# A change to a kernel

A Trainium2 kernel in raw Bass. Each change is traced through the code before it is run; then its result is given, and at the end why.

## The inputs

From the reference program:

~~~python
kernel_name = 'mk_macaron_d1_jaxref_r8_ab15b7'
~~~

The reference program's inputs, by name, type and shape:

~~~text
L0_attn_x: float32 [32, 256, 128]
L0_attn_Wqkv: float32 [384, 128]
L0_attn_bqkv: float32 [384]
L0_attn_Wout: float32 [128, 128]
L0_attn_bout: float32 [128]
L0_attn_proj: float32 [16, 8, 64]
L0_ffn_W1: float32 [128, 512]
L0_ffn_b1: float32 [512]
L0_ffn_W2: float32 [512, 128]
L0_ffn_b2: float32 [128]
L0_ffn_ln_gamma: float32 [128]
L0_ffn_ln_beta: float32 [128]
L0_ffn_Wr: float32 [128, 8]
L0_ffn_br: float32 [8]
~~~

## The kernel

This version passes the check below. Parts that the changes do not touch are left out, as marked.

~~~python
import math
from contextlib import ExitStack
import concourse.bass as bass
from concourse import mybir
F32 = mybir.dt.float32
F16 = mybir.dt.float16
F32R = mybir.dt.float32r
I32 = mybir.dt.int32
ALU = mybir.AluOpType
ACT = mybir.ActivationFunctionType
AX_X = mybir.AxisListType.X
P = 128
EPS = 1e-5
DELTA = 1e-6
LOG2E = math.log2(math.e)
SCALE, SPARSITY = 0.8, 0.1
class Steps:
    def __init__(self, eng, sem, before):
        self.eng, self.sem, self.before, self.n = eng, sem, before, 0
    def __call__(self, ins):
        self.n += 1
        ins.then_inc(self.sem, 1)
        self.eng.wait_ge(self.sem, self.before + self.n)
def changed(n):
    return max(1, int(n * SPARSITY / 2))
def macaron_kernel(nc, x_in, Wqkv, bqkv, Wout, bout, proj, W1, b1, W2, b2, gamma, beta, Wr, br, out):
    B, S, C = x_in.shape
    H, D, M = proj.shape
    FF = W1.shape[1]
    E = Wr.shape[1]
    G = B * S // P
    SUB = 4
    T = SUB * P
    NT = G // SUB
    NSEQ = T // S
    FC = FF // P
    K2 = 2 * FC
    PAIRS = H // 2
    HG = 4
    GROUPS = H // HG
    SETS = GROUPS // 2
    COPIES = P // (HG * D)
    PLACES = 2 * SETS
    VW = 32
    VROW = 2 * (2 * HG * VW + VW // 2)
    AW = S + P
    assert C == P and H * D == P and S == 2 * P and 2 * M == P and NSEQ == 2 and FC == 4
    x_dram = x_in.rearrange("b (g p) c -> p (b g) c", p=P)
    out_dram = out.rearrange("b (g p) c -> p (b g) c", p=P)
    with ExitStack() as ctx:
# ... lines 51 to 54 left out
        def sem(name):
            return ctx.enter_context(nc.semaphore(name))
        x = sb("x_all", [P, G, C])
        ident = sb("ident", [P, P])
        causal = sb("causal", [P, P])
        w1 = [sb("w1_clean", [P, FC, P]), sb("w1_perturbed", [P, FC, P])]
        w2 = [sb("w2_clean", [P, FC, P]), sb("w2_perturbed", [P, FC, P])]
        b1c = [sb("b1_clean", [P, FC]), sb("b1_perturbed", [P, FC])]
        b2c = [sb("b2_clean", [P, 1]), sb("b2_perturbed", [P, 1])]
        wqkv_sb = sb("wqkv_sb", [P, 3, C])
        wout_sb = sb("wout_sb", [P, C])
        bqk_sb = sb("bqk_sb", [P, 2])
        proj_copies = sb("proj_copies", [P, H * M])
        wr_sb = sb("wr_sb", [P, E])
        gamma_sb = sb("gamma_sb", [P, 1])
        beta_sb = sb("beta_sb", [P, 1])
        bv_rows = sb("bv_rows", [P, C])
        bv_wide = sb("bv_wide", [P, SUB, C])
        bout_rows = sb("bout_rows", [P, C])
        br_rows = sb("br_rows", [P, E])
        wv_t = sb("wv_t", [P, C])
        wout_t = sb("wout_t", [P, C])
        wout_p = sb("wout_p", [P, C])
        wqk_t = sb("wqk_t", [P, 2, C])
        wqk_h = sb("wqk_h", [P, 2, C], F32R)
# ... lines 80 to 83 left out
        wr_g = sb("wr_g", [P, VW])
        beta_wide = sb("beta_wide", [P, P])
        wr_l = sb("wr_l", [P, E])
        logit_b = sb("logit_b", [P, E])
        BITS = 31
        mag = [sb("abs_w1", [P, FF]), sb("abs_w2", [P, FF])]
        ab1 = sb("abs_b1", [P, FC])
        ab2 = sb("abs_b2", [P, 1])
        ab1_row = sb("abs_b1_row", [P, FF])
        ab2_row = sb("abs_b2_row", [P, C])
        below = [sb(f"below{g}", [P, 2, FF], F16) for g in range(2)]
        scaled = [sb("scaled_w1", [P, FF]), sb("scaled_w2", [P, FF])]
# ... lines 96 to 100 left out
        found = [sb(f"found{g}", [P, 2], I32) for g in range(2)]
        trial = [sb(f"trial{g}", [P, 2], I32) for g in range(2)]
# ... lines 103 to 105 left out
        bits = sb("bits", [P, BITS], I32)
        bits_f = sb("bits_f", [P, BITS])
# ... lines 108 to 112 left out
        var_eps = sb("var_eps", [P, SUB])
        eps_tile = sb("eps_tile", [P, SUB])
        spare = sb("spare", [P, 1])
        gelu_warm = sb("gelu_warm", [P, 1])
# ... lines 117 to 121 left out
        xnTh = sb("xnTh", [P, T], F32R)
# ... lines 123 to 125 left out
        delta_rows = sb("delta_rows", [P, P])
        delta_col = sb("delta_col", [P, 1])
        v_aug = [sb(f"v_aug{i}", [P, SUB, VROW]) for i in range(2)]
# ... lines 129 to 132 left out
        two = sb("two", [P, SUB, E])
# ... lines 134 to 138 left out
        etot = sb("etot", [P, SUB])
# ... lines 140 to 156 left out
        bk = [bank(f"bank{i}") for i in range(8)]
        X_BANK = bk[7]
        CNT_BANK = [bk[4], bk[5]]
        TOT = 4
        TOK_BANK = bk[2]
# ... lines 162 to 164 left out
        L_BANK = bk[6]
        DIAG_BANK = [[bk[2], bk[3]], [bk[0], bk[1]]]
        CROSS_BANK = [bk[4], bk[5]]
        Q_BANK, KEY_BANK = [bk[0], bk[4]], [bk[1], bk[5]]
        JOB_BANK = bk[2]
        PY_BANK, PTOK_BANK = bk[3], bk[6]
        C_BANK = bk[6]
        w1_loaded = sem("w1_loaded")
# ... lines 173 to 178 stand in the diff
        x_loaded = sem("x_loaded")
        proj_zeroed = sem("proj_zeroed")
        const_step = sem("const_step")
        const_ready = sem("const_ready")
        setup_step = sem("setup_step")
        setup_psum = sem("setup_psum")
        setup_copied = sem("setup_copied")
        search_step = sem("search_step")
# ... lines 187 to 190 left out
        b_loaded = sem("b_loaded")
        bits_ready = sem("bits_ready")
        logit_b_psum = sem("logit_b_psum")
        logit_b_copied = sem("logit_b_copied")
# ... lines 195 to 201 left out
        xnT_psum = sem("xnT_psum")
        xnT_ready = sem("xnT_ready")
        xnTh_step = sem("xnTh_step")
# ... lines 205 to 225 left out
        bias_step = sem("bias_step")
        scaled_ready = sem("scaled_ready")
# ... lines 228 to 257 left out
        newton_step = sem("newton_step")
        den_step = sem("den_step")
        ctxn_ready = sem("ctxn_ready")
        attn_psum = sem("attn_psum")
# ... lines 262 to 282 stand in the diff
                    lo = c * HG * D + j * D
                    sp.dma_start(proj_copies[lo:lo + D, :].rearrange("d (g j m) -> d g j m", j=HG, m=M)[:, :, j, :],
                                 proj.rearrange("(g j) d m -> d g j m", j=HG)[:, :, j, :]).then_inc(proj_loaded, 16)
            sp.wait_ge(setup_copied, 2)
            for g in range(GROUPS):
                for j in range(HG):
                    row = j * VW + (g % 2) * 2 * D + g // 2
                    sp.dma_start(wout_p[row:row + 2 * D - 1:2, :],
                                 wout_t[(g * HG + j) * D:(g * HG + j + 1) * D, :]).then_inc(wout_placed, 16)
            def stack(i, g, first=False):
                if g == 0:
                    sp.wait_ge(qk_low_ready, 2 * (i + 1))
                if not first:
                    sp.wait_ge(feat_psum, 2 * PAIRS * (i - 1) + 4 * (g + 1))
                for c in range(COPIES):
                    sp.dma_start(qk_stack[c * HG * D:(c + 1) * HG * D, :, g, :].bitcast(F32),
                                 qk_part[c % 2][g * HG * D:(g + 1) * HG * D, :, :].bitcast(F32)).then_inc(stacked[g], 16)
            def place(i):
                sp.wait_ge(ctxT_ready, SETS * (i + 1))
                for o in range(SETS):
                    sp.dma_start(den[o:P:2, :], ctxT[o][1:P:2, :]).then_inc(placed, 16)
                    sp.dma_start(ctxv[o:P:2, :], ctxT[o][0:P:2, :]).then_inc(placed, 16)
# ... lines 305 to 316 left out
            with sp.Fori(0, NT) as i:
                sp.wait_ge(y_added, 2 * (i + NT) + 3)
                sp.dma_start(out_dram[:, bass.ds(i * SUB, SUB), :], x[:, bass.ds(i * SUB, SUB), :]).then_inc(stored, 16)
            sp.wait_ge(stored, 16 * NT)
        @block.scalar
# ... lines 322 to 339 stand in the diff
            def ffn_body(t, n, first=False):
                for k in range(K2):
                    e, c = divmod(k, FC)
                    if k == 6:
                        xnT_copy(n + 1)
# ... lines 345 to 349 left out
                    nc.scalar.activation(hid[k % 4][:, :], H_BANK[k % 3][:, :], ACT.Gelu_apprx_tanh,
                                         bias=b1c[e][:, c:c + 1]).then_inc(hid_ready, 1)
                    if k == 1:
                        act.wait_ge(logT_psum, t + 1)
                        nc.scalar.copy(logT[:, :], L_BANK[:, 0:P]).then_inc(logT_ready, 1)
                    if k == 5:
                        act.wait_ge(hid_used, K2 * t + FC)
                        nc.scalar.activation(yT[0][:, :], Y_BANK[0][:, :], ACT.Identity,
                                             bias=b2c[0][:, 0:1]).then_inc(y_ready, 1)
                act.wait_ge(hid_used, K2 * (t + 1))
                nc.scalar.activation(yT[1][:, :], Y_BANK[1][:, :], ACT.Identity,
                                     bias=b2c[1][:, 0:1]).then_inc(y_ready, 1)
            def cnt_copy(b, g):
                act.wait_ge(cnt_psum, 2 * b + g + 1)
                nc.scalar.copy(cnt[g][:, :], CNT_BANK[g][:, 0:2]).then_inc(cnt_ready, 1)
            def ytok_keep(t):
                act.wait_ge(ytok_psum, t + 1)
                nc.scalar.copy(ytok_all[:, bass.ds(t, 1), :, :], TOK_BANK[:, :]).then_inc(ytok_kept, 1)
            def gelu(e, q, k):
                act.wait_ge(hid_psum, q + k + 1)
                if e == 1 or not isinstance(q, int):
                    act.wait_ge(hid_used, q + k - 3)
                nc.scalar.activation(hid[k][:, :], H_BANK[k % (3 if e else 2)][:, :], ACT.Gelu_apprx_tanh,
# ... lines 373 to 379 stand in the diff
                    cnt_copy(2 * t + 1, 0)
                if not first:
                    ytok_keep(t - 1)
                gelu(0, FC * t, 2)
                act.wait_ge(z_psum, t + 1)
                nc.scalar.copy(z_all[:, bass.ds(t * SUB, SUB), :],
                               L_BANK[:, P:2 * P].rearrange("p (g w) -> p g w", g=SUB)[:, :, 0:E]).then_inc(z_raw_ready, 1)
                if not last:
                    cnt_copy(2 * t + 1, 1)
                gelu(0, FC * t, 3)
                if not last:
                    cnt_copy(2 * t + 2, 0)
                    act.wait_ge(xnT_kept, t + 1)
                    xnT_copy(t + 1)
                    nc.scalar.copy(xnTh[:, :], X_BANK[:, :]).then_inc(xnTh_step, 1)
                    cnt_copy(2 * t + 2, 1)
                act.wait_ge(hid_used, FC * (t + 1))
                nc.scalar.activation(yT[0][:, :], Y_BANK[0][:, :], ACT.Identity, bias=b2c[0][:, 0:1]).then_inc(y_ready, 1)
            def perturbed_body(t, before_last=False, last=False):
                for k in range(FC):
                    gelu(1, FC * (t + NT), k)
                    if before_last and k == 2:
# ... lines 402 to 408 stand in the diff
                act.wait_ge(hid_used, FC * (t + NT + 1))
                nc.scalar.activation(yT[1][:, :], PY_BANK[:, :], ACT.Identity, bias=b2c[1][:, 0:1]).then_inc(y_ready, 1)
                if before_last:
                    qk_high(0, 1, CROSS_BANK[0])
            def features(i, g, first):
                for y in range(2):
                    for a, (src, dst) in enumerate(((Q_BANK, qf), (KEY_BANK, kf))):
# ... lines 416 to 420 left out
                        nc.scalar.activation(dst[2 * (g % 2) + y][:, :], src[y][:, :], ACT.Relu).then_inc(feat_ready, 1)
# ... lines 422 to 428 left out
            def qk_high(i, a, src=X_BANK):
                act.wait_ge(qk_psum, 2 * i + a + 1)
                if not (isinstance(i, int) and i == 0):
                    for g in range(GROUPS):
                        act.wait_ge(stacked[g], 16 * COPIES * i)
                nc.scalar.activation(qk_part[0][:, a, :], src[:, :], ACT.Identity,
                                     bias=bqk_sb[:, a:a + 1]).then_inc(qk_high_ready, 1)
# ... lines 436 to 443 left out
            def attn_body(i, first=False, second=False, last=False):
                for g in range(GROUPS):
# ... lines 446 to 451 left out
                    if g < 2 and not last:
                        qk_high(i + 1, g)
                    cross_copied(i, g, first)
                    if g == 0 and not first:
# ... lines 456 to 474 stand in the diff
            clean_body(NT - 1, False, True)
            ytok_keep(NT - 1)
            act.wait_ge(b_ready, 1)
            with act.Fori(0, NT - 2) as i:
# ... lines 479 to 485 left out
            with act.Fori(2, NT - 1) as i:
                attn_body(i)
            attn_body(NT - 1, last=True)
            ffn_body(NT, 2 * NT, True)
            with act.Fori(1, NT) as i:
# ... lines 491 to 531 stand in the diff
                step(nc.gpsimd.tensor_tensor(var_eps[:, :], mv[:, :, 1], eps_tile[:, :], ALU.add))
                nc.gpsimd.tensor_tensor(rstd[:, :], var_eps[:, :], minus_half[:, :], ALU.pow).then_inc(rstd_ready, 1)
            def second_norm(t, n, dst):
                pool.wait_ge(rstd_ready, n + 1)
                step = Steps(pool, ratio_step, 3 * t)
                step(nc.gpsimd.tensor_tensor(ratio[:, :], mv[:, :, 1], rstd[:, :], ALU.mult))
                step(nc.gpsimd.tensor_tensor(ratio[:, :], ratio[:, :], rstd[:, :], ALU.mult))
                step(nc.gpsimd.tensor_tensor(ratio[:, :], ratio[:, :], eps_tile[:, :], ALU.add))
                nc.gpsimd.tensor_tensor(dst, ratio[:, :], minus_half[:, :], ALU.pow).then_inc(rstd2_ready, 1)
            def ffn_body(t, n):
# ... lines 542 to 544 left out
                nc.gpsimd.tensor_tensor(ez[:, :, :], two[:, :, :], z[:, :, :], ALU.pow).then_inc(ez_ready, 1)
            def bout_add(i):
                xt = x[:, bass.ds(i * SUB, SUB), :]
                nc.gpsimd.tensor_tensor(xt, xt, bout_rows[:, :].unsqueeze(1).to_broadcast([P, SUB, C]),
                                        ALU.add).then_inc(bout_added, 1)
            def attn_body(i):
                pool.wait_ge(xn_ready, i + NT + 2)
                bout_add(i)
# ... lines 553 to 566 stand in the diff
            def clean_body(t):
# ... lines 568 to 576 stand in the diff
            with pool.Fori(3, 5) as i:
                clean_body(i)
            pool.wait_ge(proj_loaded, 16 * N_PROJ)
            nc.gpsimd.tensor_copy(proj_parts[:, :], proj_copies[:, :]).then_inc(proj_rounded, 1)
            with pool.Fori(5, 7) as i:
                clean_body(i)
# ... lines 583 to 590 left out
            pool.wait_ge(setup_copied, 4)
# ... lines 592 to 597 left out
            pool.wait_ge(bias_step, 4 + 2 * (FC + 1))
# ... lines 599 to 623 left out
            with pool.Fori(0, NT) as i:
                ffn_body(i + NT, i + 2 * NT)
        @block.vector
        def _(dve):
            V = nc.vector
            setup = Steps(dve, setup_step, 0)
            flat = "p c f -> p (c f)"
            def magnitude(dst, src):
# ... lines 632 to 639 stand in the diff
                    last = V.tensor_scalar(below[g][:, col, :], mag[g][:, :], trial[g][:, col:col + 1].bitcast(F32),
                                           None, ALU.is_lt)
                last.then_inc(mask_ready, 1)
            def accept(g, b, before):
                dve.wait_ge(tot_ready, before + 1)
                return V.tensor_scalar(keep[g][:, :], CNT_BANK[g][:, TOT:TOT + 2], 0.0, bits_f[:, bass.ds(b, 1)],
                                       ALU.is_le, ALU.mult)
# ... lines 647 to 654 left out
            def stats(n, tile):
                for g in range(SUB):
                    stats_part(g, tile)
                stats_end(n)
            def rank_biases(chunks):
                for c in chunks:
                    if c >= 2:
                        dve.wait_ge(bias_step, 4 + 2 * (c - 1))
                    one, every = (ab1[:, c:c + 1], ab1_row) if c < FC else (ab2[:, 0:1], ab2_row)
# ... lines 664 to 675 stand in the diff
            def propose(b, g):
                dve.wait_ge(search_step, 6 * (b - 1) + 3 * g + 3)
                V.scalar_tensor_tensor(out=trial[g][:, :], in0=keep[g][:, :], scalar=bits[:, bass.ds(b, 1)],
                                       in1=found[g][:, :], op0=ALU.bitwise_or, op1=ALU.bitwise_or).then_inc(search_step, 1)
            def test(b, g):
                dve.wait_ge(search_step, 6 * (b - 1) + 3 * g + 4)
                compare(g)
                V.tensor_tensor(found[g][:, :], found[g][:, :], keep[g][:, :], ALU.bitwise_or).then_inc(search_step, 1)
# ... lines 684 to 691 left out
            def normalise(n, tile):
                dve.wait_ge(rstd_ready, n + 1)
                for g in range(SUB):
                    last = normalise_part(g, tile)
                last.then_inc(xn_ready, 1)
            def split(high, low, src, step, count, split_ready):
                V.tensor_copy(high[:, :], src).then_inc(step, 1)
                dve.wait_ge(step, count)
                V.tensor_tensor(low[:, :], src, high[:, :].bitcast(F32), ALU.subtract).then_inc(split_ready, 1)
            def split_xnT(n, high=xnTh, low=xnTl):
                dve.wait_ge(xnT_ready, n + 1)
# ... lines 703 to 720 left out
            def clean_body(t):
                decide(2 * t + 1, 0)
                dve.wait_ge(rstd2_ready, t + 1)
                stats_part(0, t + 1)
                propose(2 * t + 1, 0)
                stats_part(1, t + 1)
                test(2 * t + 1, 0)
                stats_part(2, t + 1)
                stats_part(3, t + 1)
                stats_end(t + 1)
                decide(2 * t + 1, 1)
                propose(2 * t + 1, 1)
                test(2 * t + 1, 1)
                dve.wait_ge(xnT_psum, t + 1)
                decide(2 * t + 2, 0)
                dve.wait_ge(rstd_ready, t + 2)
                normalise_part(0, t + 1)
                propose(2 * t + 2, 0)
                normalise_part(1, t + 1)
                test(2 * t + 2, 0)
                decide(2 * t + 2, 1)
                normalise_part(2, t + 1)
                propose(2 * t + 2, 1)
                normalise_part(3, t + 1).then_inc(xn_ready, 1)
                test(2 * t + 2, 1)
                low_part(t + 1)
            def low_part(n):
                dve.wait_ge(xnTh_step, n + 1)
                V.tensor_tensor(xnTl[:, :], xnT[:, :], xnTh[:, :].bitcast(F32), ALU.subtract).then_inc(xnT_split, 1)
# ... lines 750 to 824 left out
            def diag_masked(i, g, first):
                for b in range(NSEQ):
                    for e in range(2):
                        dve.wait_ge(diag_psum, 4 * (GROUPS * i + g) + 2 * b + e + 1)
                        if b == 0 and e == 0 and not (first and g < 2):
                            dve.wait_ge(aw_used, GROUPS * i + g - 1)
                        blocks = aw[g % 2][:, b, e, :, :].rearrange("p y (k t) -> p y k t", t=P)[:, :, 0:3:2, :]
                        V.tensor_tensor(blocks, DIAG_BANK[b][e][:, :].rearrange("p (y k t) -> p y k t", y=2, k=2),
                                        causal[:, :].unsqueeze(1).unsqueeze(1).to_broadcast([P, 2, 2, P]),
                                        ALU.mult).then_inc(diag_ready, 1)
            def ctx_guess(i, first=False):
# ... lines 836 to 841 left out
                V.tensor_scalar(rden[:, :], rden[:, :], GUESS, None, ALU.mult).then_inc(guess_ready, 1)
# ... lines 843 to 846 left out
            def ctx_multiplied(i, n, first=False):
# ... lines 848 to 850 left out
                V.tensor_tensor(ctxnT[:, :], ctxv[:, :], rden[:, :], ALU.mult).then_inc(ctxn_ready, 1)
            def attn_finished(i, tile, src=X_BANK):
# ... lines 853 to 855 left out
                V.tensor_tensor(xt, src[:, :].rearrange("p (s c) -> p s c", s=SUB), xt, ALU.add).then_inc(attn_added, 1)
            def qk_low(i, a, src=X_BANK):
                dve.wait_ge(qk_high_ready, 2 * i + a + 1)
                V.scalar_tensor_tensor(out=qk_part[1][:, a, :], in0=src[:, :], scalar=bqk_sb[:, a:a + 1],
                                       in1=qk_part[0][:, a, :].bitcast(F32), op0=ALU.add,
                                       op1=ALU.subtract).then_inc(qk_low_ready, 1)
            def values(i, par, src=JOB_BANK):
                dve.wait_ge(v_psum, i + 1)
                rows = v_aug[par][:, :, :].rearrange("p s (y w) -> p (s y) w", y=2)[:, :, 0:2 * HG * VW]
                rows = rows.rearrange("p r (h w) -> p r h w", w=VW)[:, :, :, 0:2 * D:2]
                V.tensor_tensor(rows, src[:, :].rearrange("p (r h d) -> p r h d", h=2 * HG, d=D),
                                bv_wide[:, :, :].rearrange("p s (y h d) -> p (s y) h d", y=2, d=D),
# ... lines 868 to 886 stand in the diff
                        dve.wait_ge(xnT_psum, i + NT + 2)
                        normalise(i + NT + 2, following)
                    if g == 2 and not first:
                        ctx_reciprocal(i - 1, (0, 1))
# ... lines 891 to 920 stand in the diff
            def perturb_matrix(g, w):
                step(V.tensor_scalar(tier[:, :], mag[g][:, :], found[g][:, 1:2].bitcast(F32), -2.0, ALU.is_ge, ALU.mult))
                step(V.scalar_tensor_tensor(out=tier[:, :], in0=mag[g][:, :], scalar=found[g][:, 0:1].bitcast(F32),
                                            in1=tier[:, :], op0=ALU.is_le, op1=ALU.add))
                step(V.scalar_tensor_tensor(out=tier[:, :], in0=tier[:, :], scalar=-1.0, in1=scaled[g][:, :],
                                            op0=ALU.max, op1=ALU.mult))
                step(V.tensor_tensor(w[1][:, :, :].rearrange(flat), w[0][:, :, :].rearrange(flat), tier[:, :], ALU.add))
            dve.wait_ge(scaled_ready, 2)
            perturb_matrix(0, w1)
            V.tensor_copy(w1h[1][:, :, :], w1[1][:, :, :]).then_inc(w1h_p_ready, 1)
            dve.wait_ge(w1h_p_ready, 1)
            V.tensor_tensor(w1l[1][:, :, :], w1[1][:, :, :], w1h[1][:, :, :].bitcast(F32), ALU.subtract).then_inc(weights_ready, 1)
# ... lines 933 to 958 left out
        def _(pe):
            mm = nc.tensor.matmul
            pe.wait_ge(const_ready, 1)
            def count(b, g):
                pe.wait_ge(mask_ready, 2 * b + g + 1)
                for col in range(2):
                    for c in range(FC):
                        last = mm(CNT_BANK[g][:, col:col + 1], below[g][:, col, c * P:(c + 1) * P],
                                  ones16[:, 0:1], start=(c == 0), stop=(c == FC - 1))
                last.then_inc(cnt_psum, 1)
            def total(b, g):
                pe.wait_ge(cnt_ready, 2 * b + g + 1)
                mm(CNT_BANK[g][:, TOT:TOT + 2], ones16[:, :], minus_most[:, g, :], start=True, stop=False)
                mm(CNT_BANK[g][:, TOT:TOT + 2], ones16[:, :], cnt[g][:, :], start=False, stop=True).then_inc(tot_ready, 1)
            def xn_transposed(n, dst=X_BANK):
# ... lines 974 to 976 left out
                last.then_inc(xnT_psum, 1)
# ... lines 978 to 988 left out
            def logits():
                for g in range(SUB):
                    last = mm(L_BANK[g * VW:(g + 1) * VW, 0:P], wr_g[:, :], xnT[:, g * P:(g + 1) * P], start=True,
                              stop=True, tile_position=(0, g * VW))
                last.then_inc(logT_psum, 1)
            def clean_transposed(t):
                pe.wait_ge(y_ready, t + 1)
# ... lines 996 to 1001 stand in the diff
                        pe.wait_ge(hid_ready, FC * t + k - 1)
                    mm3(H_BANK[k % 2][:, :], w1h[0][:, k, :], w1l[0][:, k, :]).then_inc(hid_psum, 1)
                def output(k):
                    pe.wait_ge(hid_ready, FC * t + k + 1)
# ... lines 1006 to 1012 stand in the diff
                if not first:
                    clean_transposed(t - 1)
                hidden(2)
                if not last:
                    total(2 * t + 1, 0)
                pe.wait_ge(logT_ready, t + 1)
                nc.tensor.transpose(L_BANK[:, P:2 * P], logT[:, :], ident[:, :]).then_inc(z_psum, 1)
                output(0)
                if not last:
                    count(2 * t + 1, 1)
                hidden(3)
                if not last:
                    total(2 * t + 1, 1)
                output(1)
                if not last:
                    count(2 * t + 2, 0)
                    xn_transposed(t + 1)
                    total(2 * t + 2, 0)
                output(2)
                if not last:
                    count(2 * t + 2, 1)
                output(3)
                if not last:
                    total(2 * t + 2, 1)
            def perturbed_body(t, first=False, before_last=False, last=False):
# ... lines 1038 to 1041 left out
                def output(k):
                    pe.wait_ge(hid_ready, FC * (t + NT) + k + 1)
                    mm(PY_BANK[:, :], w2[1][:, k, :], hid[k][:, :], start=(k == 0), stop=(k == FC - 1)).then_inc(hid_used, 1)
# ... lines 1045 to 1193 left out
            def attn_body(i, par, first=False, second=False, last=False):
                for g in range(GROUPS):
# ... lines 1196 to 1228 left out
                    if g == 3 and not last:
                        pe.wait_ge(xnT_ready, i + NT + 3)
                    scores(i, g, not (last and g == 3))
                    if g > 0:
                        context(i, g - 1, par, first)
# ... lines 1234 to 1254 stand in the diff
            clean_transposed(NT - 1)
            pe.wait_ge(weights_ready, 1)
            pe.wait_ge(ytok_kept, NT)
            pe.wait_ge(z_raw_ready, NT)
            perturbed_body(0, first=True)
            with pe.Fori(1, NT - 2) as i:
# ... lines 1261 to 1296 left out
~~~

## The check

Each version is built for the chip and then run in the instruction-level simulator with its race detector on. The run must end, and the outputs must be finite and agree with the reference within bounds. A version can fail by a data race, a semaphore race, a deadlock, NaN or inf, wrong values, a read of memory that it has not written, or a refusal by the build. The simulator fills memory that was never written with NaN and refuses most reads of bytes that still belong to an earlier tile. The race detector takes semaphore waits and drains, with what follows from them, as order. Queue order serves between TensorE's matmuls and transposes, except in the row-tile case below; on another engine it does not order a compute instruction's write after an earlier compute instruction's read, whatever the distance. It also counts as data races, when nothing orders them, two engines on one PSUM bank and 32-partition quadrant, reads included; two matmuls from different row tiles of one tiling mode into one bank and quadrant; and two Pool instructions in which different Q7 cores both read or both write the same 16 partitions, the cores being counted from each operand's start partition. A wait on an engine's compute instruction covers its earlier compute instructions. Most reads of SBUF or PSUM bytes last written under another tensor's name are refused, padding included.

## Change 1, to the kernel above

~~~diff
--- before.py
+++ after.py
@@ -173,6 +173,11 @@
         w2_loaded = sem("w2_loaded")
         w_loaded = sem("w_loaded")
         cols_loaded = sem("cols_loaded")
+        late_loaded = sem("late_loaded")
+        rows_loaded = sem("rows_loaded")
+        x2_loaded = sem("x2_loaded")
+        late_step = sem("late_step")
+        late_ready = sem("late_ready")
         proj_loaded = sem("proj_loaded")
         x0_loaded = sem("x0_loaded")
         x1_loaded = sem("x1_loaded")
@@ -262,21 +267,28 @@
         attn_added = sem("attn_added")
         bout_added = sem("bout_added")
         stored = sem("stored")
-        N_W, N_COLS, N_PROJ, N_B, N_X = 3, 7, COPIES * HG, FC + 3, 7
+        N_W, N_COLS, N_LATE, N_ROWS, N_PROJ, N_B, N_X = 2, 4, 4, 2, COPIES * HG, FC + 1, 7
         XL = (G - 2 * SUB) // N_X
         block = ctx.enter_context(nc.Block())
         @block.sync
         def _(sp):
+            column = lambda v: v.rearrange("(f a) -> f a", a=1)
+            row = lambda v, n: v.rearrange("(a c) -> a c", a=1).to_broadcast([P, n])
+            sp.dma_start(x[:, 0:SUB, :], x_dram[:, 0:SUB, :]).then_inc(x0_loaded, 16)
             sp.dma_start(w1[0][:, :, :], W1.rearrange("h (c f) -> h c f", c=FC)).then_inc(w1_loaded, 16)
             sp.dma_start(w2[0][:, :, :], W2.rearrange("(c f) h -> f c h", c=FC)).then_inc(w2_loaded, 16)
+            sp.dma_start(x[:, SUB:2 * SUB, :], x_dram[:, SUB:2 * SUB, :]).then_inc(x1_loaded, 16)
             sp.dma_start(wqkv_sb[:, :, :], Wqkv.rearrange("(a o) c -> o a c", a=3)).then_inc(w_loaded, 16)
             sp.dma_start(wout_sb[:, :], Wout).then_inc(w_loaded, 16)
-            sp.dma_start(wr_sb[:, :], Wr).then_inc(w_loaded, 16)
-            sp.dma_start(x[:, 0:SUB, :], x_dram[:, 0:SUB, :]).then_inc(x0_loaded, 16)
-            sp.dma_start(x[:, SUB:2 * SUB, :], x_dram[:, SUB:2 * SUB, :]).then_inc(x1_loaded, 16)
-            sp.wait_ge(cols_loaded, 16 * N_COLS)
-            for lo in range(2 * SUB, G, XL):
+            sp.dma_start(x[:, 2 * SUB:2 * SUB + XL, :], x_dram[:, 2 * SUB:2 * SUB + XL, :]).then_inc(x2_loaded, 16)
+            sp.dma_start(ab1_row[:, :], row(b1, FF)).then_inc(rows_loaded, 16)
+            sp.dma_start(ab2_row[:, :], row(b2, C)).then_inc(rows_loaded, 16)
+            for lo in range(2 * SUB + XL, G, XL):
                 sp.dma_start(x[:, lo:lo + XL, :], x_dram[:, lo:lo + XL, :]).then_inc(x_loaded, 16)
+            for a in range(2):
+                sp.dma_start(bqk_sb[:, a:a + 1], column(bqkv[a * C:(a + 1) * C])).then_inc(late_loaded, 16)
+            sp.dma_start(bv_rows[:, :], row(bqkv[2 * C:3 * C], C)).then_inc(late_loaded, 16)
+            sp.dma_start(bout_rows[:, :], row(bout, C)).then_inc(late_loaded, 16)
             sp.wait_ge(proj_zeroed, 1)
             for c in range(COPIES):
                 for j in range(HG):
@@ -322,18 +334,13 @@
         def _(act):
             column = lambda v: v.rearrange("(f a) -> f a", a=1)
             row = lambda v, n: v.rearrange("(a c) -> a c", a=1).to_broadcast([P, n])
+            act.dma_start(wr_sb[:, :], Wr).then_inc(cols_loaded, 16)
+            act.dma_start(gamma_sb[:, :], column(gamma)).then_inc(cols_loaded, 16)
+            act.dma_start(beta_sb[:, :], column(beta)).then_inc(cols_loaded, 16)
+            act.dma_start(br_rows[:, :], row(br, E)).then_inc(cols_loaded, 16)
             for c in range(FC):
                 act.dma_start(b1c[0][:, c:c + 1], column(b1[c * P:(c + 1) * P])).then_inc(b_loaded, 16)
             act.dma_start(b2c[0][:, :], column(b2)).then_inc(b_loaded, 16)
-            act.dma_start(ab1_row[:, :], row(b1, FF)).then_inc(b_loaded, 16)
-            act.dma_start(ab2_row[:, :], row(b2, C)).then_inc(b_loaded, 16)
-            for a in range(2):
-                act.dma_start(bqk_sb[:, a:a + 1], column(bqkv[a * C:(a + 1) * C])).then_inc(cols_loaded, 16)
-            act.dma_start(gamma_sb[:, :], column(gamma)).then_inc(cols_loaded, 16)
-            act.dma_start(beta_sb[:, :], column(beta)).then_inc(cols_loaded, 16)
-            act.dma_start(bv_rows[:, :], row(bqkv[2 * C:3 * C], C)).then_inc(cols_loaded, 16)
-            act.dma_start(bout_rows[:, :], row(bout, C)).then_inc(cols_loaded, 16)
-            act.dma_start(br_rows[:, :], row(br, E)).then_inc(cols_loaded, 16)
             def xnT_copy(n, src=X_BANK):
                 act.wait_ge(xnT_psum, n + 1)
                 nc.scalar.copy(xnT[:, :], src[:, :]).then_inc(xnT_ready, 1)
@@ -373,7 +380,17 @@
                                      bias=b1c[e][:, k:k + 1]).then_inc(hid_ready, 1)
             def clean_body(t, first, last):
                 gelu(0, FC * t, 0)
+                if first:
+                    cnt_copy(0, 1)
                 gelu(0, FC * t, 1)
+                if first:
+                    act.wait_ge(setup_psum, 1)
+                    nc.scalar.copy(wv_t[:, :].rearrange("p (y o c) -> p y o c", y=2, o=SETS),
+                                   TOK_BANK[:, 0:P].rearrange("p (o y c) -> p y o c", y=2, o=SETS)).then_inc(setup_copied, 1)
+                    nc.scalar.copy(wout_t[:, :], TOK_BANK[:, P:2 * P]).then_inc(setup_copied, 1)
+                    qk_cols = TOK_BANK[:, 2 * P:4 * P].rearrange("p (a o) -> p a o", a=2)
+                    nc.scalar.copy(wqk_h[:, :, :], qk_cols).then_inc(setup_copied, 1)
+                    nc.scalar.copy(wqk_t[:, :, :], qk_cols).then_inc(setup_copied, 1)
                 act.wait_ge(logT_psum, t + 1)
                 nc.scalar.copy(logT[:, :], L_BANK[:, 0:P]).then_inc(logT_ready, 1)
                 if not last:
@@ -402,7 +419,7 @@
                         act.wait_ge(xnT_kept, NT)
                         xnT_copy(NT)
                 if before_last:
-                    act.wait_ge(cols_loaded, 16 * N_COLS)
+                    act.wait_ge(late_loaded, 16 * N_LATE)
                     qk_high(0, 0)
                 if last:
                     xnT_copy(NT + 1)
@@ -456,19 +473,13 @@
                         ctx_copy(i - 1, 1, second)
                     if g == 2:
                         ctx_copy(i, 0, first)
+            act.wait_ge(const_ready, 1)
+            nc.scalar.activation(gelu_warm[:, :], eps_tile[:, 0:1], ACT.Gelu_apprx_tanh)
+            act.wait_ge(xnT_psum, 1)
+            nc.scalar.copy(xnTh[:, :], X_BANK[:, :]).then_inc(xnTh_step, 1)
+            xnT_copy(0)
+            cnt_copy(0, 0)
             act.wait_ge(b_loaded, 16 * N_B)
-            nc.scalar.activation(gelu_warm[:, :], b2c[0][:, :], ACT.Gelu_apprx_tanh)
-            xnT_copy(0)
-            nc.scalar.copy(xnTh[:, :], X_BANK[:, :]).then_inc(xnTh_step, 1)
-            act.wait_ge(setup_psum, 1)
-            nc.scalar.copy(wv_t[:, :].rearrange("p (y o c) -> p y o c", y=2, o=SETS),
-                           bk[0][:, 0:P].rearrange("p (o y c) -> p y o c", y=2, o=SETS)).then_inc(setup_copied, 1)
-            nc.scalar.copy(wout_t[:, :], bk[0][:, P:2 * P]).then_inc(setup_copied, 1)
-            qk_cols = bk[0][:, 2 * P:4 * P].rearrange("p (a o) -> p a o", a=2)
-            nc.scalar.copy(wqk_h[:, :, :], qk_cols).then_inc(setup_copied, 1)
-            nc.scalar.copy(wqk_t[:, :, :], qk_cols).then_inc(setup_copied, 1)
-            for g in range(2):
-                cnt_copy(0, g)
             clean_body(0, True, False)
             with act.Fori(1, NT - 1) as i:
                 clean_body(i, False, False)
@@ -491,41 +502,46 @@
                 ffn_body(i + NT, i + 2 * NT)
         @block.gpsimd
         def _(pool):
-            nc.gpsimd.memset(proj_copies[:, :], 0.0).then_inc(proj_zeroed, 1)
-            nc.gpsimd.memset(ident[:, :], 0.0).then_inc(const_step, 1)
-            nc.gpsimd.memset(causal[:, :], 1.0).then_inc(const_step, 1)
-            for v in v_aug:
-                nc.gpsimd.memset(v[:, :, :], 0.0).then_inc(const_step, 1)
-            nc.gpsimd.memset(wr_g[:, :], 0.0).then_inc(const_step, 1)
             nc.gpsimd.memset(minus_half[:, :], -0.5).then_inc(const_step, 1)
             nc.gpsimd.memset(eps_tile[:, :], EPS).then_inc(const_step, 1)
-            nc.gpsimd.memset(two[:, :, :], 2.0).then_inc(const_step, 1)
+            nc.gpsimd.memset(ident[:, :], 0.0).then_inc(const_step, 1)
+            nc.gpsimd.memset(wr_g[:, :], 0.0).then_inc(const_step, 1)
             nc.gpsimd.memset(ones16[:, :], 1.0).then_inc(const_step, 1)
             for g, n_w in enumerate((C * FF, FF * C)):
                 for col, most in enumerate((changed(n_w) - 1, n_w - changed(n_w))):
                     nc.gpsimd.memset(minus_most[:, g, col:col + 1], -float(most // P)).then_inc(const_step, 1)
-            pool.wait_ge(const_step, 13)
+            pool.wait_ge(const_step, 9)
             for g, n_w in enumerate((C * FF, FF * C)):
                 for col, most in enumerate((changed(n_w) - 1, n_w - changed(n_w))):
                     nc.gpsimd.memset(minus_most[0:most % P, g, col:col + 1], -float(most // P + 1)).then_inc(const_step, 1)
             nc.gpsimd.affine_select(out=ident[:, :], in_=ident[:, :], compare_op=ALU.not_equal, fill=1.0,
                                     base=0, pattern=[[-1, P]], channel_multiplier=1).then_inc(const_step, 1)
-            nc.gpsimd.affine_select(out=causal[:, :], in_=causal[:, :], compare_op=ALU.is_ge, fill=0.0, base=0,
-                                    pattern=[[1, P]], channel_multiplier=-1).then_inc(const_step, 1)
-            for v in v_aug:
-                ones = v[:, :, :].rearrange("p s (y w) -> p (s y) w", y=2)[:, :, 0:2 * HG * VW]
-                nc.gpsimd.memset(ones.rearrange("p r (h w) -> p r h w", w=VW)[:, :, :, 1:2 * D:2], 1.0).then_inc(const_step, 1)
-            nc.gpsimd.memset(delta_rows[:, :], 0.0).then_inc(const_step, 1)
-            pool.wait_ge(const_step, 22)
-            nc.gpsimd.memset(delta_rows[:, 1:P:2], DELTA).then_inc(const_step, 1)
-            pool.wait_ge(const_step, 23)
-            nc.gpsimd.memset(etot[:, :], 0.0).then_inc(const_ready, 1)
             nc.gpsimd.memset(erec[:, :], 0.0).then_inc(y_added, 1)
             nc.gpsimd.memset(esum[:, :], 0.0).then_inc(attn_added, 1)
-            for b in range(BITS):
-                nc.gpsimd.memset(bits[:, b:b + 1], 1 << (BITS - 1 - b))
-                last = nc.gpsimd.memset(bits_f[:, b:b + 1], float(1 << (BITS - 1 - b)))
-            last.then_inc(bits_ready, 1)
+            pool.wait_ge(const_step, 14)
+            nc.gpsimd.memset(etot[:, :], 0.0).then_inc(const_ready, 1)
+            def bit_values(some):
+                for b in some:
+                    nc.gpsimd.memset(bits[:, b:b + 1], 1 << (BITS - 1 - b))
+                    last = nc.gpsimd.memset(bits_f[:, b:b + 1], float(1 << (BITS - 1 - b)))
+                last.then_inc(bits_ready, 1)
+            bit_values(range(3))
+            def attention_constants():
+                nc.gpsimd.memset(causal[:, :], 1.0).then_inc(late_step, 1)
+                for v in v_aug:
+                    nc.gpsimd.memset(v[:, :, :], 0.0).then_inc(late_step, 1)
+                nc.gpsimd.memset(two[:, :, :], 2.0).then_inc(late_step, 1)
+                nc.gpsimd.memset(delta_rows[:, :], 0.0).then_inc(late_step, 1)
+            def attention_patterns():
+                pool.wait_ge(late_step, 5)
+                nc.gpsimd.affine_select(out=causal[:, :], in_=causal[:, :], compare_op=ALU.is_ge, fill=0.0, base=0,
+                                        pattern=[[1, P]], channel_multiplier=-1).then_inc(late_step, 1)
+                for v in v_aug:
+                    ones = v[:, :, :].rearrange("p s (y w) -> p (s y) w", y=2)[:, :, 0:2 * HG * VW]
+                    nc.gpsimd.memset(ones.rearrange("p r (h w) -> p r h w", w=VW)[:, :, :, 1:2 * D:2], 1.0).then_inc(late_step, 1)
+                nc.gpsimd.memset(delta_rows[:, 1:P:2], DELTA).then_inc(late_step, 1)
+                pool.wait_ge(late_step, 9)
+                nc.gpsimd.memset(var_eps[:, :], 0.0).then_inc(late_ready, 1)
             def rstd_pow(n):
                 pool.wait_ge(stats_ready, n + 1)
                 step = Steps(pool, norm_step, 1 * n)
@@ -553,14 +569,10 @@
                 rstd_pow(i + NT + 2)
             pool.wait_ge(w1_loaded, 16)
             nc.gpsimd.tensor_copy(w1h[0][:, :, :], w1[0][:, :, :]).then_inc(w1h_ready, 1)
+            rstd_pow(0)
             pool.wait_ge(w1h_ready, 1)
             nc.gpsimd.tensor_tensor(w1l[0][:, :, :], w1[0][:, :, :], w1h[0][:, :, :].bitcast(F32),
                                     ALU.subtract).then_inc(clean_ready, 1)
-            rstd_pow(0)
-            pool.wait_ge(w2_loaded, 16)
-            for g, w in enumerate((w1, w2)):
-                nc.gpsimd.tensor_scalar(scaled[g][:, :], w[0][:, :, :].rearrange("p c f -> p (c f)"), SCALE, None,
-                                        ALU.mult).then_inc(scaled_ready, 1)
             def keep_xnT(t):
                 pool.wait_ge(xnT_ready, t + 1)
                 nc.gpsimd.tensor_copy(xnT_all[:, bass.ds(t, 1), :], xnT[:, :]).then_inc(xnT_kept, 1)
@@ -568,9 +580,18 @@
                 second_norm(t, t, rstd2_all[:, bass.ds(t * SUB, SUB)])
                 keep_xnT(t)
                 rstd_pow(t + 1)
-            with pool.Fori(0, 3) as i:
-                clean_body(i)
-            pool.wait_ge(cols_loaded, 16 * N_COLS)
+            bit_values(range(3, BITS))
+            clean_body(0)
+            nc.gpsimd.memset(proj_copies[:, :], 0.0).then_inc(proj_zeroed, 1)
+            pool.wait_ge(w2_loaded, 16)
+            for g, w in enumerate((w1, w2)):
+                nc.gpsimd.tensor_scalar(scaled[g][:, :], w[0][:, :, :].rearrange("p c f -> p (c f)"), SCALE, None,
+                                        ALU.mult).then_inc(scaled_ready, 1)
+            clean_body(1)
+            attention_constants()
+            clean_body(2)
+            attention_patterns()
+            pool.wait_ge(late_loaded, 16 * N_LATE)
             for r in range(SUB):
                 nc.gpsimd.tensor_copy(bv_wide[:, r, :].rearrange("p (y o c) -> p y o c", y=2, o=SETS),
                                       bv_rows[:, :].rearrange("p (o y c) -> p y o c", y=2, o=SETS)).then_inc(bv_ready, 1)
@@ -632,8 +653,8 @@
                 return V.tensor_scalar(dst.bitcast(I32), src.bitcast(I32), 0x7FFFFFFF, None, ALU.bitwise_and)
             for g in range(2):
                 setup(V.memset(found[g][:, :], 0))
-            for g, loaded in enumerate((w1_loaded, w2_loaded)):
-                dve.wait_ge(loaded, 16)
+            def matrix_magnitude(g):
+                dve.wait_ge((w1_loaded, w2_loaded)[g], 16)
                 setup(magnitude(mag[g][:, :], (w1, w2)[g][0][:, :, :].rearrange(flat)))
             def compare(g):
                 for col in range(2):
@@ -664,12 +685,10 @@
                     for way, (n_, op) in enumerate(((n_less, ALU.is_lt), (n_more, ALU.is_gt))):
                         V.tensor_scalar(compared[:, way, c % 2, 0:every.shape[1]], every[:, :], one, None, op, ALU.add,
                                         accum_out=n_[:, c:c + 1]).then_inc(bias_step, 1)
-            dve.wait_ge(x0_loaded, 16)
-            stats(0, 0)
-            dve.wait_ge(bits_ready, 1)
-            step = Steps(dve, search_step, 0)
-            for g in range(2):
-                step(V.tensor_tensor(trial[g][:, :], found[g][:, :], bits[:, 0:1].to_broadcast([P, 2]), ALU.bitwise_or))
+            first_step = Steps(dve, search_step, 0)
+            def first_trial(g):
+                first_step(V.tensor_tensor(trial[g][:, :], found[g][:, :], bits[:, 0:1].to_broadcast([P, 2]),
+                                           ALU.bitwise_or))
                 compare(g)
             def decide(b, g):
                 accept(g, b - 1, 2 * (b - 1) + g).then_inc(search_step, 1)
@@ -868,19 +887,19 @@
                                 ALU.add).then_inc(v_ready, 1)
             def attn_body(i, par, following, first=False, second=False, before_last=False, last=False):
                 for g in range(GROUPS):
+                    if g < 2 and not last:
+                        qk_low(i + 1, g)
                     if g == 2:
                         if not last:
                             values(i + 1, 1 - par)
                         if not (first or second):
                             attn_finished(i - 2, i - 2)
-                    diag_masked(i, g, first)
-                    if g < 2 and not last:
-                        qk_low(i + 1, g)
                     if g == 3 and not last:
                         if before_last:
                             split_xnT(i + NT + 2)
                         else:
                             split_xnT(i + NT + 2, anTh, anTl)
+                    diag_masked(i, g, first)
                     if g == 0 and not last:
                         stats(i + NT + 2, following)
                     if g == 1 and not last:
@@ -891,30 +910,44 @@
                     if g == 3 and not first:
                         ctx_reciprocal(i - 1, (2, 3))
                         ctx_multiplied(i - 1, SUB * i, second)
-            normalise(0, 0)
+            dve.wait_ge(x0_loaded, 16)
+            stats(0, 0)
+            matrix_magnitude(0)
             dve.wait_ge(const_ready, 1)
-            dve.wait_ge(w_loaded, 16 * N_W)
             dve.wait_ge(cols_loaded, 16 * N_COLS)
             setup(V.tensor_scalar(wr_g[:, 0:E], wr_sb[:, :], gamma_sb[:, 0:1], LOG2E, ALU.mult, ALU.mult))
+            normalise(0, 0)
+            dve.wait_ge(bits_ready, 1)
+            first_trial(0)
+            matrix_magnitude(1)
+            dve.wait_ge(xnT_ready, 1)
+            low_part(0)
+            first_trial(1)
             setup(V.tensor_scalar(wr_l[:, :], wr_sb[:, :], LOG2E, None, ALU.mult))
             setup(V.tensor_copy(beta_wide[:, :], beta_sb[:, 0:1].to_broadcast([P, P])))
+            dve.wait_ge(x1_loaded, 16)
+            clean_body(0)
+            dve.wait_ge(logit_b_psum, 1)
+            V.scalar_tensor_tensor(out=logit_b[:, :], in0=br_rows[:, :], scalar=LOG2E, in1=L_BANK[:, 2 * P:2 * P + E],
+                                   op0=ALU.mult, op1=ALU.add).then_inc(logit_b_copied, 1)
+            dve.wait_ge(bits_ready, 2)
+            dve.wait_ge(x2_loaded, 16)
+            clean_body(1)
+            dve.wait_ge(b_loaded, 16 * N_B)
+            dve.wait_ge(rows_loaded, 16 * N_ROWS)
+            for dst, src in ((ab1, b1c[0]), (ab2, b2c[0]), (ab1_row, ab1_row), (ab2_row, ab2_row)):
+                magnitude(dst[:, :], src[:, :]).then_inc(bias_step, 1)
+            clean_body(2)
+            dve.wait_ge(x_loaded, 16 * (N_X - 1))
+            dve.wait_ge(bias_step, 4)
+            for c in range(FC + 1):
+                rank_biases(range(c, c + 1))
+                clean_body(3 + c)
+            dve.wait_ge(late_ready, 1)
             V.tensor_tensor(delta_rows[:, :], delta_rows[:, :], ident[:, :], ALU.mult).then_inc(delta_step, 1)
             dve.wait_ge(delta_step, 1)
             V.tensor_reduce(delta_col[:, :], delta_rows[:, :], AX_X, ALU.add).then_inc(delta_ready, 1)
-            dve.wait_ge(b_loaded, 16 * N_B)
-            for dst, src in ((ab1, b1c[0]), (ab2, b2c[0]), (ab1_row, ab1_row), (ab2_row, ab2_row)):
-                magnitude(dst[:, :], src[:, :]).then_inc(bias_step, 1)
-            dve.wait_ge(bias_step, 4)
-            rank_biases(range(1))
-            low_part(0)
-            dve.wait_ge(logit_b_psum, 1)
-            V.scalar_tensor_tensor(out=logit_b[:, :], in0=br_rows[:, :], scalar=LOG2E, in1=bk[1][:, 64:64 + E],
-                                   op0=ALU.mult, op1=ALU.add).then_inc(logit_b_copied, 1)
-            rank_biases(range(1, FC + 1))
-            dve.wait_ge(x1_loaded, 16)
-            clean_body(0)
-            dve.wait_ge(x_loaded, 16 * N_X)
-            with dve.Fori(1, NT - 1) as i:
+            with dve.Fori(4 + FC, NT - 1) as i:
                 clean_body(i)
             search_end()
             step = Steps(dve, perturb_step, 0)
@@ -996,6 +1029,15 @@
                 for g in range(SUB):
                     last = nc.tensor.transpose(TOK_BANK[:, g * P:(g + 1) * P], yT[0][:, g * P:(g + 1) * P], ident[:, :])
                 last.then_inc(ytok_psum, 1)
+            def weights_transposed():
+                pe.wait_ge(w_loaded, 16 * N_W)
+                nc.tensor.transpose(TOK_BANK[:, 0:P], wqkv_sb[:, 2, :], ident[:, :])
+                nc.tensor.transpose(TOK_BANK[:, P:2 * P], wout_sb[:, :], ident[:, :])
+                for a in range(2):
+                    last = nc.tensor.transpose(TOK_BANK[:, (2 + a) * P:(3 + a) * P], wqkv_sb[:, a, :], ident[:, :])
+                last.then_inc(setup_psum, 1)
+                pe.wait_ge(setup_step, 7)
+                mm(L_BANK[:, 2 * P:2 * P + E], beta_wide[:, :], wr_l[:, :], start=True, stop=True).then_inc(logit_b_psum, 1)
             def clean_body(t, first, last):
                 def hidden(k):
                     if k >= 2:
@@ -1006,7 +1048,12 @@
                     mm(Y_BANK[0][:, :], w2[0][:, k, :], hid[k][:, :], start=(k == 0), stop=(k == FC - 1)).then_inc(hid_used, 1)
                 pe.wait_ge(xnT_split, t + 1)
                 hidden(0)
+                if first:
+                    count(0, 1)
+                    total(0, 1)
                 hidden(1)
+                if first:
+                    weights_transposed()
                 logits()
                 if not last:
                     count(2 * t + 1, 0)
@@ -1234,21 +1281,12 @@
                     elif not first:
                         context(i - 1, GROUPS - 1, 1 - par, False)
             xn_transposed(0)
-            pe.wait_ge(w_loaded, 16 * N_W)
-            nc.tensor.transpose(bk[0][:, 0:P], wqkv_sb[:, 2, :], ident[:, :])
-            nc.tensor.transpose(bk[0][:, P:2 * P], wout_sb[:, :], ident[:, :])
-            for a in range(2):
-                last = nc.tensor.transpose(bk[0][:, (2 + a) * P:(3 + a) * P], wqkv_sb[:, a, :], ident[:, :])
-            last.then_inc(setup_psum, 1)
-            pe.wait_ge(setup_step, 7)
-            mm(bk[1][:, 64:64 + E], beta_wide[:, :], wr_l[:, :], start=True, stop=True).then_inc(logit_b_psum, 1)
+            count(0, 0)
+            total(0, 0)
             pe.wait_ge(clean_ready, 1)
+            clean_body(0, True, False)
             pe.wait_ge(setup_copied, 4)
             pe.wait_ge(logit_b_copied, 1)
-            for g in range(2):
-                count(0, g)
-                total(0, g)
-            clean_body(0, True, False)
             with pe.Fori(1, NT - 1) as i:
                 clean_body(i, False, False)
             clean_body(NT - 1, False, True)
~~~

### Trace

1. Hunks in order.
- Semaphores: five new ones.
- SP: loads reordered; N_W=2, N_COLS=4, N_LATE=4, N_ROWS=2, N_B=5; `x2_loaded` split from `x_loaded`.
- ACT DMAs: `wr_sb`, gamma, beta, `br_rows`, then b1 and b2.
- ACT `clean_body`: for the first tile, `cnt_copy(0,1)` and the setup copies from `TOK_BANK`.
- ACT `perturbed_body`: waits on `late_loaded`. ACT start: `xnTh` copy before `xnT_copy(0)`, and `gelu_warm` from `eps_tile`.
- Pool: constants split by `const_step`, `late_step` and `bits_ready`; scaling and attention constants placed among clean bodies.
- DVE: matrix magnitudes and first trials ahead of body 0, biases spread among the bodies up to 7; `attn_body` puts `qk_low` and `split_xnT` before `diag_masked`.
- PE: `weights_transposed` moves to `TOK_BANK` (bk[2]) and `L_BANK` (bk[6]); `count` and `total` for bit 0 move.

2. DMA counts. `cols_loaded` gets wr, gamma, beta, br = 64 = 16*4. `w_loaded` gets wqkv and wout = 32. `b_loaded` gets 4+1 = 80. `rows_loaded` gets 32. `late_loaded` gets 2+1+1 = 64. The Trainium skill's DMA page says only the full count means landed data; each wait here asks for the full total. One `clean_body` per bit pair with BITS=31 fits NT=16, G=64 and XL=8. `x_loaded` has starts 16,24,...,56: six DMAs, and the wait is 16*(N_X-1)=96.

3. Tiles of x. Body 0 takes stats of tile 1 (groups 4..7) after `x1_loaded`. Bodies 1 and 2 take tiles 2 and 3 (groups 8..15), all inside the `x2_loaded` transfer. Body 3 takes tile 4 (group 16 on), after the 96 wait. The loop gives bodies 3..7, then `Fori(4 + FC, NT - 1)` gives 8..14; none missed or doubled.

4. Pool constants. `const_step`: minus_half, eps, ident, wr_g, ones16 = 5, minus_most 4 = 9; four partial memsets and one affine_select = 14. Both waits match. `late_step`: causal, two v_aug, two, delta_rows = 5; causal, two v_aug, delta = 9. Both match.

5. Could `memset(var_eps[:, :], 0.0)` overtake the read of `var_eps` by `rstd_pow(3)` in `clean_body(2)`? Queue order does not cover a write after a read. The wait `late_step, 9` needs four increments issued after `clean_body(2)`, and so covers that pow. The next write, in `rstd_pow(4)`, follows `ratio_step` waits on instructions later than the memset. Ordered both ways.

6. Bits. `bit_values(range(3))` fills columns 0..2 before `bits_ready` 1. DVE body 0 proposes bits 1 and 2 and accepts bits 0 and 1. Body 1 uses 3 and 4 after `bits_ready, 2`. Pool's later memsets touch other columns.

7. DVE steps. `setup_step`: found 1,2; mag0 3; wr_g 4; mag1 5; wr_l 6; beta_wide 7, matching `pe.wait_ge(setup_step, 7)`. `search_step`: first trials 1 and 2; decide(1,0) 3, propose waits 3 and makes 4, test waits 4 and makes 5; decide(1,1) 6, propose waits 6. `wr_g` is written before `low_part(0)`, and PE reads it after `xnT_split` 1.

8. Start-up cycle? DVE normalises tile 0 and masks (0,0); PE transposes, then `count(0,0)`; ACT copies `xnTh`, `xnT`, then cnt 1; PE does `total(0,0)`. DVE waits `xnT_ready` 1 and `low_part` waits `xnTh_step` 1, so the swapped copy order is covered. Pool finishes `rstd_pow(0)` and w1l for `clean_ready`. PE: hidden(0), count(0,1) on mask 2, total(0,1) on cnt 2. ACT gives cnt 2 after gelu 0, which needs only hid_psum 1. hidden(1), then transposes; ACT takes gelu 1, then `setup_psum`. DVE reaches step 7 without needing PE beyond tile 0's transposes. No cycle.

9. `TOK_BANK`. Body 0 has no `clean_transposed`; the next write there is in body 1, after PE's `setup_copied, 4`. The four transposes fill columns 0..511. H_BANK's definition is left out; the clean bodies index only its first two.

10. `L_BANK`. The beta matmul writes columns 256 on with start=True; logits then write 0:P and the transpose P:2P. Does a later start erase the product? The skill's PSUM page says first_mm clears bits, not data, so the finished product stays. Does the DVE read collide with ACT's logT or z copies in the same bank? DVE reads after `low_part(1)`, which waits `xnTh_step` 2; ACT issues that after both copies, and the copies themselves followed the PE writes. PE's next `L_BANK` write waits `logit_b_copied` 1. The bank is exclusive during the read.

11. Biases. Four magnitudes make `bias_step` 4; ranks add 2 each to 14 before body 7. Pool waits for 14 only after its clean bodies; DVE gets there needing only Pool bodies up to 6. Chunk c≥2 waits 4+2(c-1), so the c%2 buffer is free. `late_ready` precedes DVE's `delta_rows` product and all uses of `causal` and `v_aug` in attention.

12. Other removed waits. Pool no longer waits `cols_loaded`, and lines 592 to 597 are left out. Anything there reading gamma or beta follows `setup_copied` 4, which follows `setup_psum`, `xnT_split` 1 and DVE's `cols_loaded` wait. DVE reads `bqk_sb` after `qk_high_ready`, which follows ACT's `late_loaded` wait. Pool's bv and bout uses follow its own such wait. `proj_copies` is zeroed before SP's proj loads; Pool waits for those loads only after body 4, and SP has no wait before `proj_zeroed`.

13. Attention order. Does `qk_low(i+1,g)` before `diag_masked(i,g)` close a cycle? It needs qk_psum and ACT's `qk_high(i+1,g)`, issued before `cross_copied(i,g)`. The PE lines placing the qk matmuls are left out; of the masks, the visible `context(i, g-1)` needs only the earlier group's. `qk_part[1]` is safe because ACT waited on `stacked`. At g=3 the split needs `xnT_ready` i+NT+3, which PE itself waits for before `scores(i,3)`, so it does not depend on diag(3). The split's overwrite follows `values(i+1)`, which waited on `v_psum`. The printed lines show no cycle.

14. Weighing. No printed line gives a fault. The riskiest new access is the late DVE read of `L_BANK`, closed by `dve.wait_ge(xnTh_step, n + 1)` and PE's `logit_b_copied` wait. The residual risk is the unseen PE attention order and the unseen `delta_ready` consumers. The forecast is a pass.

Verdict before the run: it passes the check (chance of passing: 82 in 100).

### Result

The version passed the check.

## Why change 1 passed

A near version failed with a data race:

~~~text
PsumBankConflict: PSUM bank conflict (core 0): PE WRITE(bank6) and the earlier DVE READ(bank6) both use PSUM bank 6, partitions 0-31, and nothing orders them: the earlier instruction is DVE instruction #62 and engine PE is only synchronized with DVE instructions through #61.
[cut]
~~~

From that version to this one:

~~~diff
--- before.py
+++ after.py
@@ -1287,4 +1287,5 @@
             clean_body(0, True, False)
             pe.wait_ge(setup_copied, 4)
+            pe.wait_ge(logit_b_copied, 1)
             with pe.Fori(1, NT - 1) as i:
                 clean_body(i, False, False)
~~~

Rule, from the check and the Trainium skill's PSUM page: two engines on one bank and quadrant must be ordered, even when their columns differ. The new risk is `L_BANK`, bk[6]. It holds the beta product from column 256 on, while `logits()` writes columns 0 to 127 in four partition strips.

DVE reads that product after `clean_body(0)`. Its read is safe against ACT's copies of body 0, because `low_part(1)` waits for `xnTh_step` 2, which follows both of those copies of the bank.

PE must still be held back. Its body 1 begins with a wait for `xnT_split` 2, but `low_part(1)` produces that increment just before the `logit_b` read. Without another wait, `logits()` of body 1 may write bank 6 during the read. `pe.wait_ge(logit_b_copied, 1)` closes this, since the read itself increments that semaphore.

The near version lacks only that line. Its message reports a PE write and DVE read #62 on bank 6, partitions 0-31, with PE synchronized only through #61. That fits #61 as likely `low_part(1)`, #62 as likely the `logit_b` instruction, and the write as likely the first strip of `logits()`. `setup_copied` is incremented by ACT before DVE's read, so it orders nothing there.

The trace in hindsight. The forecast was right. Step 10 decided it: it ordered DVE's read after ACT's copies through `xnTh_step` 2, and PE's next `L_BANK` write after the read through `logit_b_copied` 1. The near version's message confirms the second half. Recounted: six `x_loaded` transfers give 96, `const_step` reaches 14, `late_step` 9, `setup_step` 7, `bias_step` 14. Step 9 (`H_BANK`), step 12 (Pool's unprinted lines) and step 13 (PE's attention order) rested partly on left-out lines. The pass settles for the checker the doubts of step 14 about the attention order and the `delta_ready` consumers; it settles nothing about a chip.

To carry over. When a result moves into a PSUM bank that a loop reuses, check that the writer's next access is ordered after the last read, for instance by waiting on an increment made by that read itself or by a later compute instruction of its engine. A wait on the reader's instruction just before that read leaves the bank open.
